# A change to a kernel

A Trainium2 kernel in Tile for eight cores. Each change is traced through the code before it is run; then its result is given, and at the end why.

## The inputs

From the reference program:

~~~python
kernel_name = 'mk_prb_d1_jaxref_r8_8cc22e'
~~~

The reference program's inputs, by name, type and shape, before any split over the cores:

~~~text
L0_attn_x: bfloat16 [32, 256, 128]
L0_attn_Wq: bfloat16 [128, 128]
L0_attn_Wk: bfloat16 [128, 128]
L0_attn_Wv: bfloat16 [128, 256]
L0_attn_Wg: bfloat16 [128, 256]
L0_attn_Wgk: bfloat16 [128, 4]
L0_attn_bgk: bfloat16 [4]
L0_attn_Wo: bfloat16 [256, 128]
L0_attn_gnorm_w: bfloat16 [64]
L0_ffn_gate_w: bfloat16 [128, 8]
L0_ffn_w1: bfloat16 [8, 128, 512]
L0_ffn_b1: bfloat16 [8, 512]
L0_ffn_w2: bfloat16 [8, 512, 128]
L0_ffn_b2: bfloat16 [8, 128]
~~~

## The kernel

This version passes the check below.

~~~python
import ml_dtypes
import numpy as np
from concourse import mybir, bass
from concourse.libnrt import (TRN2_NUM_CORES_PER_NODE, PhysicalAddress,
                              get_dma_mask_from_physical, logical_to_physical_core_id)
from concourse.kernels.custom_comms.operand import DstId, remote_transfer
BF = mybir.dt.bfloat16
F16 = mybir.dt.float16
F32 = mybir.dt.float32
I32 = mybir.dt.int32
U16 = mybir.dt.uint16
ACTF = mybir.ActivationFunctionType
ALU = mybir.AluOpType
AX = mybir.AxisListType
ENG = mybir.EngineType
NB = 4
NJ = 8
CAP = 192
NSLOT = 8 * CAP
BIG = 1e30
GROUPS = [(0, 4), (4, 8)]
ORDER = """
wu.0 wu.3 wu.2 wu.4 bn.2 wu.5 bn.1 ag.2 bn.4 xr.0 bn.6 bn.3 wu.1 ag.1 bn.0 xt.0:A bn.5 xr.1 ag.0 bn.7 ag.4
wu.6 ag.3 ag.7 ag.5 ln.0 ag.6 s16 xt.1:V cg ln.1 le.0 gh le.1 wu.7 nmr.0 gh2 xn.0:A xn.2:P wu.8 nmr.1 xn.3:V
lg xn.5:V xn.7:A xn.4:P xn.1:V tn.1 xn.6:V cc tn.0 ch xe.1:A tn.3 c5:V ch1 tn.2 xe.0:A vp.1 xe.3:V xe.2:A gk.0
ch2 qp.0 ve.1:A z.0 w0:P vp.0 ch3 z2.0 gk.1 ch5 kp.0 ge.0 ch4 qe.0 z.1 qp.1 ve.0:V vp.3 gf.0 ke.0:A rk z2.1
gg.0 ve.3:V kp.1 gm.1.1:P ge.1 qe.1 dec.0.1 ke.1:V gm.1.0:P gf.1 deb.0.2 D.0.1 gg.1 wo:V gm.2.1:P w1 dec.2.1
sl D.0.2 w2 sl1 dec.3.1 gm.2.0:P w3 D.2.1 sl2 mk:V fv dec.1.0 sl3 gm.3.0:P D.3.1 dec.2.2 c0 ra sc.0.1 ra2
D.1.0 mk1:P c1 ra1 dec.3.0 rc:P bq deb.0.0 D.2.2 gm.3.1:P dm.1.0:V D.3.0 iv c4 c2 dm.2.2:P D.0.0 dec.3.2 i0
sc.1.1 dm.3.0:P D.3.2 dec.1.2 P.0.2 ir wu.9 D.1.2 P.0.3 dec.2.0 dm.3.2:P dec.1.1 D.2.0 i1 dm.1.2:P sc.1.0
D.1.1 fm wu.10 dm.2.0:V ga.1 gp.1 fi gp.0 P.1.1 if vp.2 P.1.2 hp.4.0 ve.2:A ga.0 hp.6.0 P.1.0 gl.4.0 sc.2.0
P.1.3 hu.7.1 P.2.0 o.1 P.2.1 hu.0.1 ov.1:V gb.0.1.0 sc.3.1 gb.0.1.1 P.3.3 gb.7.1.1 sq.1:P sc.0.0 gl.6.0 P.3.2
hp.2.0 gb.7.1.0 P.0.0 hp.0.0 gl.2.0 P.0.1 ms.1 hu.3.1 gl.0.0 sc.3.0 rq.1 gb.3.1.1 hu.2.1 rr.1 P.3.1 o.0
gb.3.1.0 gb.2.1.0 P.3.0 hu.1.1 gb.2.1.1 hu.3.0 hu.1.0 ov.0:V gb.1.1.1 o.3 gb.1.0.1 rb.1 gb.1.0.0 sq.0:P ov.3:V
gb.1.1.0 hu.5.1 yd.0 gb.3.0.0 on.1 gb.5.1.1 hu.5.0 gb.5.1.0 ms.0 sq.3:V yd.1 gb.3.0.1 rq.0 gb.5.0.1 ms.3 rr.0
hu.4.1 ye.0:V gb.5.0.0 hu.6.1 gb.4.1.0 hu.7.0 rq.3 yd.2 gb.6.1.0 gb.6.1.1 sc.2.1 gb.7.0.1 yd.3 rr.3 gb.7.0.0
P.2.2 gb.4.1.1 rb.0 ye.1:V si.0 yd.6 P.2.3 yd.4 on.0 yg.0.1 o.2 yd.5 ov.2:V si.1 yd.7 yg.0.0 ye.2:A og.0:V
rb.3 og.1:V ye.3:A wx.0 sq.2:V gp.2 yg.1.0 w.0 on.3 si.2 ms.2 wx.1 gp.3 rq.2 we.0:A w.1 si.3 wx.2 rr.2 yt.0
we.1:A yt.1 em.0.1 wx.3 em.0.0 em.1.0 em.1.1 yg.1.1 og.3:V rb.2 w.3 on.2 we.3:A yt.3 og.2:V yt.2 em.3.0 w.2
em.3.1 we.2:A em.2.0 em.2.1
"""
def input_shard_spec():
    return {"L0_attn_x": (("core_a", "core_b", "hbm"), None, None)}
def _routes(node):
    table = {}
    for lg in range(TRN2_NUM_CORES_PER_NODE):
        ps = logical_to_physical_core_id(lg, node, trn_type="TRN2")
        p0 = logical_to_physical_core_id(lg - lg % 8, node, trn_type="TRN2")
        table[ps] = (lg % 8, p0, get_dma_mask_from_physical(ps, p0))
    return table
def _bf_consts():
    i = np.arange(128)
    u, t = i[:, None], i[None, :]
    parts = {
        "ident": np.eye(128),
        "cm": np.eye(128) - 1.0 / 128.0,
        "lt": (u < t) * 1.0,
        "gt": (u > t) * 1.0,
        "le": (u <= t) * 1.0,
        "nle": (u <= t) * -1.0,
        "bigi": -BIG * np.eye(128),
        "blk": ((u // 64) == (t // 64)) / 64.0,
        "sel16": ((u % 16) == (t % 16)) * 1.0,
        "ec": (i[:, None] == 0) * CAP * np.tile(np.arange(8), 8)[None, :],
    }
    off, cols = {}, []
    n = 0
    for k, v in parts.items():
        off[k] = (n, v.shape[1])
        n += v.shape[1]
        cols.append(v)
    return np.concatenate(cols, 1).astype(ml_dtypes.bfloat16), off
def _f_consts():
    p = np.arange(128)[:, None]
    jj = np.arange(8)[None, :]
    e = np.arange(8)
    parts = {
        "tok": 256.0 * (jj // 2) + 2 * p + (jj % 2),
        "tie": np.tile(8.0 - e, 8)[None, :].repeat(128, 0),
        "q16": np.arange(16)[None, :].repeat(128, 0),
        "c96": 16.0 * np.arange(96)[None, :].repeat(128, 0),
        "g8": (p // 16 == np.arange(8)[None, :]) * 1.0,
    }
    off, cols = {}, []
    n = 0
    for k, v in parts.items():
        off[k] = (n, v.shape[1])
        n += v.shape[1]
        cols.append(v.astype(np.float32))
    return np.ascontiguousarray(np.concatenate(cols, 1).astype(np.float32)), off
def kernel(tc, ins, outs):
    nc = tc.nc
    out = outs[0]
    x = ins["L0_attn_x"]
    bf_np, bf_off = _bf_consts()
    f_np, f_off = _f_consts()
    bf_tab = nc.inline_tensor(bf_np, name="bf_tab")
    NA = 384
    f_tab = nc.inline_tensor(f_np, name="f_tab")
    V, S, P, T = nc.vector, nc.scalar, nc.gpsimd, nc.tensor
    mm = nc.tensor.matmul
    with tc.sbuf_pool(name="sb", bufs=1) as sb, \
            tc.psum_pool(name="ps", bufs=2) as pp, \
            tc.manual_schedule(engines={ENG.PE, ENG.Activation, ENG.DVE, ENG.Pool}):
        def ps(shape, dt, name):
            return pp.tile(shape, dt, name=name, tag="ps", bufs=8)
        def sbt(shape, dt, name):
            return sb.tile(shape, dt, name=name)
        def bc(ap, n):
            return ap.unsqueeze(2).to_broadcast([128, ap.shape[1], n])
        xt = sbt([128, NB, 2, 128], BF, "xt")
        cb = sbt([128, bf_np.shape[1]], BF, "cb")
        cf = sbt([128, f_np.shape[1]], F32, "cf")
        def C(k):
            o, n = bf_off[k]
            return cb[:, o:o + n]
        def CF(k):
            o, n = f_off[k]
            return cf[:, o:o + n]
        def ldx(eng, b):
            eng.dma_start(out=xt[:, b], in_=x[b].rearrange("(p j) d -> p j d", j=2))
        gw = sbt([128, 8], BF, "gw")
        wq = sbt([128, 128], BF, "wq")
        wk_ = sbt([128, 128], BF, "wk_")
        wv = sbt([128, 256], BF, "wv")
        wg = sbt([128, 256], BF, "wg")
        wgk = sbt([128, 4], BF, "wgk")
        wo = sbt([128, 2, 128], BF, "wo")
        bgk = sbt([128, 4], F32, "bgk")
        gn = sbt([128, 1], F32, "gn")
        b1p = sbt([128, 512], BF, "b1p")
        b2p = sbt([128, 128], BF, "b2p")
        b1c = sbt([128, 8, 4], BF, "b1c")
        b1f = sbt([128, 8, 4], F32, "b1f")
        w1 = sbt([128, 8, 512], BF, "w1")
        w2 = sbt([128, 8, 4, 128], BF, "w2")
        ones = sbt([128, 128], BF, "ones")
        epsc = sbt([128, 1], F32, "epsc")
        aq = sbt([128, NJ, 128], F16, "aq")
        sel16 = sbt([128, 128], F16, "sel16")
        P.memset(epsc[:], 1e-5)
        wz = sbt([128, 512], BF, "wz")
        V.memset(wz[:], 0.0)
        V.memset(b1p[:], 0.0)
        V.memset(b2p[:], 0.0)
        P.memset(ones[:], 1.0)
        V.memset(aq[:], 0.0)
        xv = x.rearrange("b (p j) d -> p b (j d)", j=2)
        xtv = xt[:].rearrange("p b j d -> p b (j d)")
        nc.sync.dma_start(out=xtv[:, 0:2], in_=xv[:, 0:2])
        S.dma_start(out=xtv[:, 2:4], in_=xv[:, 2:4])
        nc.sync.dma_start(out=cb[:, 0:NA], in_=bf_tab[:, 0:NA])
        S.dma_start(out=wgk[:], in_=ins["L0_attn_Wgk"][:, :])
        S.preload_act_table_set("natural_log_exp_and_others")
        P.dma_start(out=bgk[:], in_=ins["L0_attn_bgk"][:].partition_broadcast(128))
        nc.sync.dma_start(out=wq[:], in_=ins["L0_attn_Wq"][:, :])
        nc.sync.dma_start(out=wk_[:], in_=ins["L0_attn_Wk"][:, :])
        nc.sync.dma_start(out=cb[:, NA:], in_=bf_tab[:, NA:])
        nc.sync.dma_start(out=wv[:], in_=ins["L0_attn_Wv"][:, :])
        P.dma_start(out=gw[:], in_=ins["L0_ffn_gate_w"][:, :])
        for hh in range(2):
            P.dma_start(out=gn[64 * hh:64 * hh + 64, :],
                              in_=ins["L0_attn_gnorm_w"].rearrange("(p o) -> p o", o=1))
        nc.sync.dma_start(out=cf[:], in_=f_tab[:, :])
        nc.sync.dma_start(out=wg[:], in_=ins["L0_attn_Wg"][:, :])
        nc.sync.dma_start(out=b1c[:], in_=ins["L0_ffn_b1"].rearrange("e (f c) -> f e c", c=4))
        nc.sync.dma_start(out=wo[:], in_=ins["L0_attn_Wo"].rearrange("(c p) d -> p c d", p=128))
        nc.sync.dma_start(out=b1p[0:8, :], in_=ins["L0_ffn_b1"][:, :])
        nc.sync.dma_start(out=b2p[0:8, :], in_=ins["L0_ffn_b2"][:, :])
        for q in range(2):
            s = slice(4 * q, 4 * q + 4)
            nc.sync.dma_start(out=w1[:, s], in_=ins["L0_ffn_w1"][s].rearrange("e d f -> d e f"))
            nc.sync.dma_start(out=w2[:, s], in_=ins["L0_ffn_w2"][s].rearrange("e (p c) d -> p e c d", c=4))
        recv = sbt([128, 8, NB, 256], BF, "recv")
        xn = sbt([128, NJ, 128], BF, "xn")
        xnT = sbt([128, NB, 256], BF, "xnT")
        xnf = xnT[:].rearrange("p a b -> p (a b)")
        xT = sbt([128, NJ, 128], BF, "xT")
        st = sbt([128, NJ, 6], F32, "st")
        mv = sbt([128, NJ, 2], F32, "mv")
        rstd = sbt([128, NJ], F32, "rstd")
        lnv = sbt([128, NJ], F32, "lnv")
        nmr = sbt([128, NJ], F32, "nmr")
        ghi = sbt([128, 8], BF, "ghi")
        glo = sbt([128, 8], BF, "glo")
        gb = sbt([128, NB, 2, 4], BF, "gb")
        gm = sbt([128, NB, 2, 4, 128], BF, "gm")
        qT = sbt([128, 1024], BF, "qT")
        kT = sbt([128, 1024], BF, "kT")
        v = sbt([128, 8, 256], BF, "v")
        dd = sbt([128, NB, 3, 4, 128], BF, "dd")
        pm = sbt([128, NB, 4, 384], BF, "pm")
        osv = sbt([128, NB, 2, 256], BF, "osv")
        sq = sbt([128, NB, 2, 256], BF, "sq")
        rs = sbt([128, NB, 2, 2, 2], BF, "rs")
        rl = sbt([128, NB, 8], F32, "rl")
        nhalf = sbt([128, 8], F32, "nhalf")
        mk0 = sbt([128, NJ, 8], F32, "mk0")
        wsb = sbt([128, NB, 2, 128], F32, "wsb")
        mk = sbt([128, NJ, 8], BF, "mk")
        mb = sbt([128, 512], F32, "mb")
        fvb = sbt([128, 1], BF, "fvb")
        flag = sbt([128, 1], I32, "flag")
        hF = sbt([128, 4, 512], BF, "hF")
        P.memset(nhalf[:], -0.5)
        lm = sbt([128, NJ, 8], F32, "lm")
        sc = sbt([128, NJ, 8], F32, "sc")
        mx = sbt([128, NJ], F32, "mx")
        m2 = sbt([128, NJ], F32, "m2")
        oh = sbt([128, NJ, 8], BF, "oh")
        ohf = oh[:].rearrange("p a b -> p (a b)")
        lim = sbt([128, NJ], F32, "lim")
        rke = sbt([128, NJ, 8], F32, "rke")
        pos = sbt([128, NJ], F32, "pos")
        ovf = sbt([128, NJ], F32, "ovf")
        posi = sbt([128, NJ], I32, "posi")
        pq = sbt([128, NJ], I32, "pq")
        pc = sbt([128, NJ], F16, "pc")
        c16 = sbt([128, 96, NJ], F16, "c16")
        bq = sbt([128, 96, NJ], F16, "bq")
        inv0 = sbt([128, 96], F16, "inv0")
        inv = sbt([128, 96], U16, "inv")
        xsT = sbt([128, NSLOT], BF, "xsT")
        ssum = sbt([128, NJ], F32, "ssum")
        ew = sbt([128, NJ], F32, "ew")
        b2T = sbt([128, 8], F32, "b2T")
        wos = sbt([128, 2, 128], BF, "wos")
        pg = sbt([128, NJ, 8], F16, "pg")
        hT = sbt([128, 8, 4, CAP], BF, "hT")
        sg = sbt([128, NB, 2, 256], BF, "sg")
        groups = GROUPS
        ytg = [sbt([128, (hi - lo) * CAP + 2], BF, f"yT{lo}") for lo, hi in groups]
        cmg = sbt([128, 2, 66], U16, "cmg")
        off16 = sbt([128, 2 * 64], F16, "off16")
        yg = [[sbt([128, 520], BF, f"yg{g}{hf}") for hf in range(2)] for g in range(len(groups))]
        P.memset(cmg[:], 0)
        P.memset(off16[:], 0.0)
        for g, (lo, hi) in enumerate(groups):
            P.memset(off16[0:16, 64 * g:64 * g + 64], float(1 - lo * CAP))
            P.memset(ytg[g][:, 0:1], 0.0)
            P.memset(ytg[g][:, (hi - lo) * CAP + 1:(hi - lo) * CAP + 2], 0.0)
        bank = {}
        VP = {"P": P, "V": V, "": V}
        def evac(eng, out, in_):
            (S.copy if eng == "A" else V.tensor_copy)(out=out, in_=in_)
        def f_wu(eng, i):
            if i == 0:
                bank["wu"] = ps([128, 512], F32, "wu")
            mm(bank["wu"][:], lhsT=wz[:, 0:128], rhs=wz[:], start=True, stop=True)
        def f_bn(eng, jj):
            V.bn_stats(out=st[:, jj, :], in_=xt[:, jj // 2, jj % 2, :])
        def f_ag(eng, jj):
            V.bn_aggr(out=mv[:, jj, :], in_=st[:, jj, :])
        def f_ln(eng, q):
            js = slice(4 * q, 4 * q + 4)
            S.activation(out=lnv[:, js], in_=mv[:, js, 1], func=ACTF.Ln, bias=epsc[:])
        def f_le(eng, q):
            js = slice(4 * q, 4 * q + 4)
            S.activation(out=rstd[:, js], in_=lnv[:, js], func=ACTF.Exp, scale=-0.5)
        def f_nmr(eng, q):
            js = slice(4 * q, 4 * q + 4)
            V.scalar_tensor_tensor(out=nmr[:, js], in0=mv[:, js, 0], scalar=-1.0, in1=rstd[:, js],
                                   op0=ALU.mult, op1=ALU.mult)
        def f_xn(eng, jj):
            xin = xt[:, jj // 2, jj % 2, :]
            if eng == "A":
                S.activation(out=xn[:, jj, :], in_=xin, func=ACTF.Identity,
                             scale=rstd[:, jj:jj + 1], bias=nmr[:, jj:jj + 1])
            else:
                {"P": P, "V": V}[eng].tensor_scalar(out=xn[:, jj, :], in0=xin, scalar1=rstd[:, jj:jj + 1],
                                                    scalar2=nmr[:, jj:jj + 1], op0=ALU.mult, op1=ALU.add)
        def f_tn(eng, b):
            bank["xnp", b] = t = ps([128, 2, 128], BF, "xnp")
            for j in range(2):
                T.transpose(out=t[:, j, :], in_=xn[:, 2 * b + j, :], identity=C("ident"))
        def f_xe(eng, b):
            evac(eng, xnT[:, b, :].rearrange("d (p j) -> d j p", j=2), bank["xnp", b][:])
        zt = [sbt([128, 4, 4], F32, f"z{q}") for q in range(2)]
        zb = [sbt([128, 16], F32, f"za{q}") for q in range(2)]
        def f_gk(eng, q):
            bank["gk", q] = t = ps([128, 4, 4], F32, "gk")
            for i in range(4):
                tt = 4 * q + i
                mm(t[:, i, :], lhsT=xnf[:, 128 * tt:128 * tt + 128], rhs=wgk[:], start=True, stop=True)
        def f_z(eng, q):
            V.tensor_tensor(out=zt[q][:], in0=bank["gk", q][:], in1=bgk[:].unsqueeze(1).to_broadcast([128, 4, 4]),
                            op=ALU.add)
        def f_z2(eng, q):
            zf = zt[q][:].rearrange("p a b -> p (a b)")
            V.scalar_tensor_tensor(out=zb[q][:], in0=zf, scalar=-1.0, in1=zf, op0=ALU.mult, op1=ALU.min)
        def f_ge(eng, q):
            S.activation(out=zb[q][:], in_=zb[q][:], func=ACTF.Exp)
        def f_gf(eng, q):
            S.activation(out=zb[q][:], in_=zb[q][:], func=ACTF.Ln, bias=1.0)
        def f_gg(eng, q):
            V.scalar_tensor_tensor(out=gb[:, 2 * q:2 * q + 2].rearrange("p b t h -> p (b t h)"),
                                   in0=zt[q][:].rearrange("p a h -> p (a h)"), scalar=0.0, in1=zb[q][:],
                                   op0=ALU.min, op1=ALU.subtract)
        def f_gm(eng, b, t):
            if eng == "P":
                P.affine_select(out=gm[:, b, t], in_=bc(gb[:, b, t], 128), pattern=[[0, 4], [1, 128]],
                                compare_op=ALU.is_ge, fill=0.0, base=0, channel_multiplier=-1)
            else:
                V.tensor_tensor(out=gm[:, b, t], in0=C("le").unsqueeze(1).to_broadcast([128, 4, 128]),
                                in1=bc(gb[:, b, t], 128), op=ALU.mult)
        def cum(t, b, tile, start):
            for h in range(4):
                mm(t[:, h, :], lhsT=gb[:, b, tile, h:h + 1].to_broadcast([128, 128]), rhs=C("le"),
                   start=start and h == 0, stop=h == 3, skip_group_check=True)
        def gts(t):
            mm(t[:], lhsT=C("bigi"), rhs=C("gt").unsqueeze(1).to_broadcast([128, 4, 128]), start=True, stop=False,
               skip_group_check=True)
        def f_dec(eng, b, i):
            bank["d", b, i] = t = ps([128, 4, 128], F32, "d")
            if i == 1:
                mm(t[:], lhsT=C("gt"), rhs=bc(gb[:, b, 0], 128), start=True, stop=False, skip_group_check=True)
                cum(t, b, 1, False)
            else:
                mm(t[:], lhsT=C("gt"), rhs=gm[:, b, i // 2], start=True, stop=True)
        def f_dek(eng, b, i):
            bank["d", b, i] = t = ps([128, 4, 128], F32, "d")
            gts(t)
            mm(t[:], lhsT=C("gt"), rhs=gm[:, b, i // 2], start=False, stop=True, skip_group_check=True)
        def f_deb(eng, b, i):
            bank["d", b, i] = t = ps([128, 4, 128], F32, "d")
            gts(t)
            mm(t[:], lhsT=C("nle"), rhs=bc(gb[:, b, i // 2], 128), start=False, stop=False, skip_group_check=True)
            cum(t, b, i // 2, False)
        def f_D(eng, b, i):
            S.activation(out=dd[:, b, i], in_=bank["d", b, i][:], func=ACTF.Exp, scale=1.0 / 16.0)
        def f_dm(eng, b, i):
            if eng == "P":
                P.affine_select(out=dd[:, b, i], in_=dd[:, b, i], pattern=[[0, 4], [1, 128]],
                                compare_op=ALU.is_ge, fill=0.0, base=0, channel_multiplier=-1)
            else:
                V.tensor_tensor(out=dd[:, b, i], in0=dd[:, b, i],
                                in1=C("le").unsqueeze(1).to_broadcast([128, 4, 128]), op=ALU.mult)
        def f_qp(eng, q):
            bank["q", q] = t = ps([128, 512], F32, "q")
            mm(t[:], lhsT=wq[:], rhs=xnf[:, 512 * q:512 * q + 512], start=True, stop=True)
        def f_qe(eng, q):
            S.activation(out=qT[:, 512 * q:512 * q + 512], in_=bank["q", q][:], func=ACTF.Copy,
                         scale=float(32 ** -0.5))
        def f_kp(eng, q):
            bank["k", q] = t = ps([128, 512], F32, "k")
            mm(t[:], lhsT=wk_[:], rhs=xnf[:, 512 * q:512 * q + 512], start=True, stop=True)
        def f_ke(eng, q):
            evac(eng, kT[:, 512 * q:512 * q + 512], bank["k", q][:])
        def f_vp(eng, b):
            bank["v", b] = t = ps([128, 2, 256], F32, "v")
            for i in range(2):
                tt = 2 * b + i
                mm(t[:, i, :], lhsT=xnf[:, 128 * tt:128 * tt + 128], rhs=wv[:], start=True, stop=True)
        def f_ve(eng, b):
            evac(eng, v[:, 2 * b:2 * b + 2, :], bank["v", b][:])
        def f_sc(eng, b, pr):
            t0, t1 = 256 * b, 256 * b + 128
            ts = [ps([128, 384], F32, "a") for _ in range(2)]
            for c0, kk, n in ((0, t0, 256), (256, t1, 128)):
                for i in range(2):
                    hp = slice(64 * pr + 32 * i, 64 * pr + 32 * i + 32)
                    mm(ts[i][:, c0:c0 + n], lhsT=kT[hp, kk:kk + 128], rhs=qT[hp, kk:kk + n], start=True, stop=True)
            for i in range(2):
                bank["a", b, 2 * pr + i] = ts[i]
        def f_P(eng, b, h):
            V.tensor_tensor(out=pm[:, b, h].rearrange("s (i t) -> s i t", i=3),
                            in0=bank["a", b, h][:].rearrange("s (i t) -> s i t", i=3), in1=dd[:, b, :, h, :],
                            op=ALU.mult)
        def f_o(eng, b):
            bank["o", b] = t = ps([128, 2, 256], F32, "o")
            for pr in range(2):
                for h in (2 * pr, 2 * pr + 1):
                    m = 64 * (h % 2)
                    mm(t[m:m + 64, pr, :], lhsT=v[:, 2 * b, 64 * h:64 * h + 64], rhs=pm[:, b, h, 0:256],
                       start=True, stop=False, skip_group_check=True)
                for h in (2 * pr, 2 * pr + 1):
                    m = 64 * (h % 2)
                    mm(t[m:m + 64, pr, 128:256], lhsT=v[:, 2 * b + 1, 64 * h:64 * h + 64],
                       rhs=pm[:, b, h, 256:384], start=False, stop=True, skip_group_check=True)
        def f_ov(eng, b):
            evac(eng, osv[:, b], bank["o", b][:])
        def f_sq(eng, b):
            if eng == "A":
                S.activation(out=sq[:, b], in_=osv[:, b], func=ACTF.Square)
            else:
                VP[eng].tensor_tensor(out=sq[:, b], in0=osv[:, b], in1=osv[:, b], op=ALU.mult)
        def f_ms(eng, b):
            bank["m", b] = t = ps([128, 2, 2, 2], F32, "m")
            for i in range(2):
                for c in range(2):
                    mm(t[:, i, c, :], lhsT=sq[:, b, c, 128 * i:128 * i + 128], rhs=C("blk")[:, 0:128:64],
                       start=True, stop=True)
        def f_rq(eng, b):
            V.tensor_scalar(out=rl[:, b], in0=bank["m", b][:].rearrange("p a b c -> p (a b c)"), scalar1=1e-5,
                            scalar2=None, op0=ALU.add)
        def f_rr(eng, b):
            P.tensor_tensor(out=rs[:, b].rearrange("p a b c -> p (a b c)"), in0=rl[:, b], in1=nhalf[:], op=ALU.pow)
        def f_rl(eng, b):
            S.activation(out=rl[:, b], in_=bank["m", b][:].rearrange("p a b c -> p (a b c)"), func=ACTF.Ln,
                         bias=epsc[:])
        def f_ra_(eng, b):
            S.activation(out=rs[:, b].rearrange("p a b c -> p (a b c)"), in_=rl[:, b], func=ACTF.Exp, scale=-0.5)
        def f_rb(eng, b):
            bank["r", b] = t = ps([128, 2, 256], F32, "r")
            for j in range(2):
                for c in range(2):
                    for i in range(2):
                        mm(t[64 * i:64 * i + 64, c, 128 * j:128 * j + 128],
                           lhsT=rs[:, b, j, c, i:i + 1].to_broadcast([128, 64]), rhs=C("ident"), start=True, stop=True)
        def f_on(eng, b):
            V.tensor_tensor(out=osv[:, b], in0=osv[:, b], in1=bank["r", b][:], op=ALU.mult)
        def f_xr(eng, q):
            bank["xr", q] = t = ps([128, 4, 128], BF, "xr")
            for i in range(4):
                jj = 4 * q + i
                T.transpose(out=t[:, i, :], in_=xt[:, jj // 2, jj % 2, :], identity=C("ident"))
        def f_xt(eng, q):
            evac(eng, xT[:, 4 * q:4 * q + 4, :], bank["xr", q][:])
        def f_cg(eng):
            bank["cg"] = t = ps([128, 8], F32, "cg")
            mm(t[:], lhsT=C("cm"), rhs=gw[:], start=True, stop=True)
        def f_gh(eng):
            V.tensor_copy(out=ghi[:], in_=bank["cg"][:])
        def f_gh2(eng):
            V.tensor_tensor(out=glo[:], in0=bank["cg"][:], in1=ghi[:], op=ALU.subtract)
        def f_lg(eng):
            bank["lg"] = t = ps([128, NJ, 8], F32, "lg")
            for jj in range(NJ):
                mm(t[:, jj, :], lhsT=xT[:, jj, :], rhs=ghi[:], start=True, stop=False)
                mm(t[:, jj, :], lhsT=xT[:, jj, :], rhs=glo[:], start=False, stop=True)
        def f_ch(eng):
            V.tensor_reduce(out=mx[:], in_=bank["lg"][:], axis=AX.X, op=ALU.max)
        def f_ch1(eng):
            V.tensor_tensor(out=lm[:], in0=bank["lg"][:], in1=bc(mx[:], 8), op=ALU.subtract)
        def f_ch2(eng):
            V.scalar_tensor_tensor(out=sc[:].rearrange("p a b -> p (a b)"), in0=lm[:].rearrange("p a b -> p (a b)"),
                                   scalar=0.0, in1=CF("tie"), op0=ALU.is_equal, op1=ALU.mult)
        def f_ch3(eng):
            V.tensor_reduce(out=m2[:], in_=sc[:], axis=AX.X, op=ALU.max)
        def f_ch4(eng):
            V.tensor_tensor(out=oh[:], in0=sc[:], in1=bc(m2[:], 8), op=ALU.is_equal)
        def f_ch5(eng):
            V.tensor_scalar(out=lim[:], in0=m2[:], scalar1=float(-CAP), scalar2=float(9 * CAP), op0=ALU.mult,
                            op1=ALU.add)
        def f_rk(eng):
            bank["rk"] = t = ps([128, NJ * 8], F32, "rk")
            mm(t[:], lhsT=C("lt"), rhs=ohf, start=True, stop=False, skip_group_check=True)
            for k in range(1, NJ):
                mm(t[:, 8 * k:], lhsT=ones[:], rhs=ohf[:, 0:64 - 8 * k], start=False, stop=False,
                   skip_group_check=True)
            mm(t[:], lhsT=ones[:], rhs=C("ec"), start=False, stop=True, skip_group_check=True)
        def f_sl(eng):
            V.tensor_tensor(out=rke[:], in0=bank["rk"][:].rearrange("p (a b) -> p a b", b=8), in1=oh[:], op=ALU.mult)
        def f_sl1(eng):
            V.tensor_reduce(out=pos[:], in_=rke[:], axis=AX.X, op=ALU.add)
        def f_sl2(eng):
            V.tensor_tensor(out=ovf[:], in0=pos[:], in1=lim[:], op=ALU.is_ge)
        def f_sl3(eng):
            V.scalar_tensor_tensor(out=posi[:], in0=ovf[:], scalar=4096.0, in1=pos[:], op0=ALU.mult, op1=ALU.add)
        aqs = aq[:, :, 0:16]
        def f_ra(eng):
            V.tensor_scalar(out=pq[:], in0=posi[:], scalar1=15, scalar2=None, op0=ALU.bitwise_and)
        def f_ra1(eng):
            V.tensor_tensor(out=pc[:], in0=posi[:], in1=pq[:], op=ALU.subtract)
        def f_ra2(eng):
            VP[eng].tensor_tensor(out=aqs, in0=CF("q16").unsqueeze(1).to_broadcast([128, NJ, 16]), in1=bc(pq[:], 16),
                                  op=ALU.is_equal)
        def f_cc(eng):
            P.tensor_copy(out=c16[:], in_=CF("c96").unsqueeze(2).to_broadcast([128, 96, NJ]))
        def f_s16(eng):
            P.tensor_copy(out=sel16[:], in_=C("sel16"))
        def f_bq(eng):
            V.tensor_tensor(out=bq[:], in0=c16[:], in1=pc[:].unsqueeze(1).to_broadcast([128, 96, NJ]),
                            op=ALU.is_equal)
        def f_rc(eng):
            VP[eng].tensor_tensor(out=aqs, in0=aqs, in1=bc(CF("tok"), 16), op=ALU.mult)
        def f_iv(eng):
            bank["iv"] = t = ps([128, 96], F32, "iv")
            for jj in range(NJ):
                mm(t[:], lhsT=aq[:, jj, :], rhs=bq[:, :, jj], start=(jj == 0), stop=(jj == NJ - 1))
        def f_i0(eng):
            V.tensor_copy(out=inv0[:], in_=bank["iv"][:])
        def f_ir(eng):
            bank["ir"] = t = ps([128, 96], F32, "ir")
            mm(t[:], lhsT=sel16[:], rhs=inv0[:], start=True, stop=True)
        def f_i1(eng):
            V.tensor_copy(out=inv[:], in_=bank["ir"][:])
        def f_ga(eng, q):
            P.indirect_copy(xsT[:, 768 * q:768 * q + 768], xnf, inv[:, 48 * q:48 * q + 48], True)
        def f_w0(eng):
            VP[eng].tensor_tensor(out=lm[:], in0=lm[:], in1=bc(rstd[:], 8), op=ALU.mult)
        def f_w1(eng):
            S.activation(out=lm[:], in_=lm[:], func=ACTF.Exp)
        def f_w2(eng):
            V.tensor_reduce(out=ssum[:], in_=lm[:], axis=AX.X, op=ALU.add)
        def f_w3(eng):
            V.reciprocal(out=ew[:], in_=ssum[:])
        def f_wo(eng):
            VP[eng].tensor_scalar(out=wos[:], in0=wo[:], scalar1=gn[:], scalar2=None, op0=ALU.mult)
        def f_mk(eng):
            VP[eng].tensor_tensor(out=mk0[:], in0=oh[:], in1=bc(ew[:], 8), op=ALU.mult)
        def f_mk1(eng):
            VP[eng].tensor_tensor(out=mk[:], in0=mk0[:], in1=bc(ovf[:], 8), op=ALU.mult)
        def f_fv(eng):
            V.tensor_reduce(out=fvb[:], in_=ovf[:], axis=AX.X, op=ALU.max)
        def f_fm(eng):
            bank["F0"] = t = ps([128, 512], F32, "F0")
            mm(t[:, 0:1], lhsT=ones[:], rhs=fvb[:], start=True, stop=True)
        def f_fi(eng):
            V.tensor_scalar(out=flag[:], in0=bank["F0"][:, 0:1], scalar1=1.0, scalar2=None, op0=ALU.min)
        def f_if(eng):
            n = nc.values_load(flag[0:1, 0:1], min_val=0, max_val=1,
                               skip_runtime_bounds_check_because="the flag is min(count, 1)")
            h_ps, y_ps = bank["F0"], ps([128, 512], F32, "F1")
            with tc.If(n > 0, preferred_fallthrough_block=False):
                with tc.For_i(0, 8) as e:
                    for hf in range(2):
                        for k in range(4):
                            mm(y_ps[:, 128 * k:128 * k + 128],
                               lhsT=mk[:, 4 * hf + k, bass.ds(e, 1)].to_broadcast([128, 128]), rhs=C("ident"),
                               start=True, stop=True)
                        V.tensor_copy(out=mb[:], in_=y_ps[:])
                        for c in range(4):
                            mm(h_ps[:], lhsT=w1[:, bass.ds(e, 1), :].rearrange("d o (f c) -> d (o c) f", c=4)[:, c, :],
                               rhs=xnf[:, 512 * hf:512 * hf + 512], start=True, stop=True)
                            S.activation(out=hF[:, c, :], in_=h_ps[:], func=ACTF.Gelu,
                                         bias=b1f[:, bass.ds(e, 1), c:c + 1].rearrange("p o c -> p (o c)"))
                        for c in range(4):
                            mm(y_ps[:], lhsT=w2[:, bass.ds(e, 1), c, :].rearrange("p o d -> p (o d)"), rhs=hF[:, c, :],
                               start=(c == 0), stop=(c == 3))
                        mbv = mb[:].rearrange("d (k t) -> d k t", k=4)
                        for bb in range(2):
                            V.scalar_tensor_tensor(
                                out=mbv[:, 2 * bb:2 * bb + 2, :],
                                in0=y_ps[:].rearrange("d (b p j) -> d b j p", b=2, j=2)[:, bb], scalar=b2T[:, bass.ds(e, 1)],
                                in1=mbv[:, 2 * bb:2 * bb + 2, :], op0=ALU.add, op1=ALU.mult)
                        V.tensor_tensor(out=xT[:, 4 * hf:4 * hf + 4, :], in0=xT[:, 4 * hf:4 * hf + 4, :], in1=mbv,
                                        op=ALU.add)
            S.preload_act_table_set("gelu_and_others")
        def f_c0(eng):
            VP[eng].tensor_tensor(out=pg[:], in0=CF("g8").unsqueeze(1).to_broadcast([128, NJ, 8]),
                                  in1=bc(posi[:], 8), op=ALU.mult)
        def f_c1(eng):
            bank["cm"] = t = ps([128, 192], F32, "cm")
            tg = t[:, 0:128].rearrange("p (g s) -> p g s", g=2)
            for g in range(2):
                mm(tg[:, g, :], lhsT=sel16[:], rhs=pg[:].rearrange("p a b -> p (a b)"), start=(g == 0), stop=False,
                   skip_group_check=True)
            mm(t[:, 0:128], lhsT=sel16[:], rhs=off16[:], start=False, stop=True, skip_group_check=True)
            mm(t[:, 128:136], lhsT=b2p[:], rhs=C("ident")[:, 0:8], start=True, stop=True, skip_group_check=True)
        def f_c2(eng):
            V.tensor_scalar(out=cmg[:, :, 0:64], in0=bank["cm"][:, 0:128].rearrange("p (g s) -> p g s", g=2),
                            scalar1=0.0, scalar2=float(4 * CAP + 1), op0=ALU.max, op1=ALU.min)
        def f_c4(eng):
            V.tensor_copy(out=b2T[:], in_=bank["cm"][:, 128:136])
        def f_c5(eng):
            VP[eng].tensor_copy(out=b1f[:], in_=b1c[:])
        def f_hp(eng, e, q, bias=True):
            bank["h", e, q] = t = ps([128, 2, 256], F32, "h")
            for i in range(2):
                c = 2 * q + i
                if bias:
                    mm(t[:, i, 0:CAP], lhsT=b1p[:].rearrange("r (f c) -> r c f", c=4)[:, c, :],
                       rhs=C("ident")[:, e:e + 1].to_broadcast([128, CAP]), start=True, stop=False)
                mm(t[:, i, 0:CAP], lhsT=w1[:, e, :].rearrange("d (f c) -> d c f", c=4)[:, c, :],
                   rhs=xsT[:, CAP * e:CAP * e + CAP], start=not bias, stop=True)
        def f_hu(eng, e, q):
            f_hp(eng, e, q, False)
        def f_gl(eng, e, q):
            S.activation(out=hT[:, e, 2 * q:2 * q + 2, :], in_=bank["h", e, q][:, :, 0:CAP], func=ACTF.Gelu)
        def f_gb(eng, e, q, i):
            c = 2 * q + i
            S.activation(out=hT[:, e, c, :], in_=bank["h", e, q][:, i, 0:CAP], func=ACTF.Gelu, bias=b1f[:, e, c:c + 1])
        def f_yd(eng, e):
            if e % 2 == 0:
                bank["y", e // 2] = ps([128, 2, CAP], F32, "y")
            y = bank["y", e // 2][:, e % 2, :]
            mm(y, lhsT=b2p[:], rhs=C("ident")[:, e:e + 1].to_broadcast([128, CAP]), start=True, stop=False)
            for c in range(4):
                mm(y, lhsT=w2[:, e, c, :], rhs=hT[:, e, c, :], start=False, stop=(c == 3))
        def f_ye(eng, p):
            g, r = p // 2, 1 + 2 * CAP * (p % 2)
            evac(eng, ytg[g][:, r:r + 2 * CAP], bank["y", p][:].rearrange("p a b -> p (a b)"))
        def f_yg(eng, g, hf):
            P.indirect_copy(yg[g][hf][:, 0:516], ytg[g][:], cmg[:, g, 32 * hf:32 * hf + 33], True)
        def f_gp(eng, b):
            bank["g", b] = t = ps([128, 2, 256], F32, "g")
            for c in range(2):
                mm(t[:, c, :], lhsT=wg[:, 128 * c:128 * c + 128], rhs=xnT[:, b, :], start=True, stop=True)
        def f_si(eng, b):
            S.activation(out=sg[:, b], in_=bank["g", b][:], func=ACTF.Silu)
        def f_og(eng, b):
            VP[eng].tensor_tensor(out=osv[:, b], in0=osv[:, b], in1=sg[:, b], op=ALU.mult)
        def f_wx(eng, b):
            bank["w", b] = t = ps([128, 2, 128], F32, "w")
            for j in range(2):
                mm(t[:, j, :], lhsT=xT[:, 2 * b + j, :], rhs=C("ident"), start=(j == 0), stop=False,
                   skip_group_check=True)
        def f_w(eng, b):
            for j in range(2):
                for c in range(2):
                    mm(bank["w", b][:, j, :], lhsT=osv[:, b, c, :].rearrange("f (p j) -> f j p", j=2)[:, j, :],
                       rhs=wos[:, c, :], start=False, stop=(c == 1), skip_group_check=True)
        def f_yt(eng, b):
            bank["yt", b] = t = ps([128, 2, 128], F32, "yt")
            n = len(groups)
            for j in range(2):
                o = 256 * (b % 2) + 128 * j
                for g in range(n):
                    mm(t[:, j, :], lhsT=yg[g][b // 2][:, o:o + 128], rhs=C("ident"), start=(g == 0), stop=(g == n - 1))
        def f_we(eng, b):
            evac(eng, wsb[:, b], bank["w", b][:])
        def f_em(eng, b, j):
            jj = 2 * b + j
            V.scalar_tensor_tensor(out=recv[:, 0, b, 128 * j:128 * j + 128], in0=bank["yt", b][:, j, :],
                                   scalar=ew[:, jj:jj + 1], in1=wsb[:, b, j, :], op0=ALU.mult, op1=ALU.add)
        ops = {k[2:]: fn for k, fn in locals().items() if k.startswith("f_") and callable(fn)}
        for item in ORDER.split():
            name, _, eng = item.partition(":")
            parts = name.split(".")
            ops[parts[0]](eng, *[int(i) for i in parts[1:]])
        same = _routes(0) == _routes(1)
        ov = out.rearrange("(r b) (p j) d -> b p r (j d)", b=NB, j=2)
        seq = sorted(range(NB), key=lambda b: max(ORDER.find(f"em.{b}.{j}") for j in range(2)))
        with tc.collective(replica_groups=[list(range(8))], shared_outs=[recv[:, 1:8]], sems=NB) as cc:
            for arm in tc.SwitchCoreId([ENG.Pool, ENG.SP], n=TRN2_NUM_CORES_PER_NODE if same else 512):
                rt = _routes(arm.node_id_4 & 1)
                rank, p0, mask = rt[arm.pa.phys]
                if rank == 0:
                    cc.wait_entry_barrier(synchronizes=[recv[:, 1:8, bb] for bb in range(NB)])
                    tot = sum(bin(m).count("1") for (r, p, m) in rt.values() if p == arm.pa.phys and r != 0)
                    for b in seq:
                        nc.sync.dma_start(out=ov[b, :, 0], in_=recv[:, 0, b])
                        cc.wait_inc(cc.sems[b], tot, acquire=[recv[:, 1:8, b]])
                        nc.sync.dma_start(out=ov[b, :, 1:8], in_=recv[:, 1:8, b])
                else:
                    pa = PhysicalAddress.from_phys(p0)
                    for b in seq:
                        cc.remote_dma_fused([remote_transfer(
                            dst_ids=[DstId(rid=pa.rid, pnc=pa.pnc)], dma_engine_mask=mask,
                            remote_sem=cc.sems[b].sem, src=recv[:, 0, b], dst=recv[:, rank, b])])
~~~

## The check

Each version is built for the chip and then run in the instruction-level simulator with its race detector on. The run must end, and the outputs must be finite and agree with the reference within bounds. A version can fail by a data race, a semaphore race, a deadlock, NaN or inf, wrong values, a read of memory that it has not written, or a refusal by the build. The simulator fills memory that was never written with NaN and refuses most reads of bytes that still belong to an earlier tile. Tile gives a tile its slot at its first write; tiles of one tag take their slots in the order in which the code first writes them, while other ready work may be reordered; a deadlock over slots is found when the kernel is built.

## Change 1, to the kernel above

~~~diff
--- before.py
+++ after.py
@@ -20,24 +20,23 @@
 BIG = 1e30
 GROUPS = [(0, 4), (4, 8)]
 ORDER = """
-wu.0 wu.3 wu.2 wu.4 bn.2 wu.5 bn.1 ag.2 bn.4 xr.0 bn.6 bn.3 wu.1 ag.1 bn.0 xt.0:A bn.5 xr.1 ag.0 bn.7 ag.4
-wu.6 ag.3 ag.7 ag.5 ln.0 ag.6 s16 xt.1:V cg ln.1 le.0 gh le.1 wu.7 nmr.0 gh2 xn.0:A xn.2:P wu.8 nmr.1 xn.3:V
-lg xn.5:V xn.7:A xn.4:P xn.1:V tn.1 xn.6:V cc tn.0 ch xe.1:A tn.3 c5:V ch1 tn.2 xe.0:A vp.1 xe.3:V xe.2:A gk.0
-ch2 qp.0 ve.1:A z.0 w0:P vp.0 ch3 z2.0 gk.1 ch5 kp.0 ge.0 ch4 qe.0 z.1 qp.1 ve.0:V vp.3 gf.0 ke.0:A rk z2.1
-gg.0 ve.3:V kp.1 gm.1.1:P ge.1 qe.1 dec.0.1 ke.1:V gm.1.0:P gf.1 deb.0.2 D.0.1 gg.1 wo:V gm.2.1:P w1 dec.2.1
-sl D.0.2 w2 sl1 dec.3.1 gm.2.0:P w3 D.2.1 sl2 mk:V fv dec.1.0 sl3 gm.3.0:P D.3.1 dec.2.2 c0 ra sc.0.1 ra2
-D.1.0 mk1:P c1 ra1 dec.3.0 rc:P bq deb.0.0 D.2.2 gm.3.1:P dm.1.0:V D.3.0 iv c4 c2 dm.2.2:P D.0.0 dec.3.2 i0
-sc.1.1 dm.3.0:P D.3.2 dec.1.2 P.0.2 ir wu.9 D.1.2 P.0.3 dec.2.0 dm.3.2:P dec.1.1 D.2.0 i1 dm.1.2:P sc.1.0
-D.1.1 fm wu.10 dm.2.0:V ga.1 gp.1 fi gp.0 P.1.1 if vp.2 P.1.2 hp.4.0 ve.2:A ga.0 hp.6.0 P.1.0 gl.4.0 sc.2.0
-P.1.3 hu.7.1 P.2.0 o.1 P.2.1 hu.0.1 ov.1:V gb.0.1.0 sc.3.1 gb.0.1.1 P.3.3 gb.7.1.1 sq.1:P sc.0.0 gl.6.0 P.3.2
-hp.2.0 gb.7.1.0 P.0.0 hp.0.0 gl.2.0 P.0.1 ms.1 hu.3.1 gl.0.0 sc.3.0 rq.1 gb.3.1.1 hu.2.1 rr.1 P.3.1 o.0
-gb.3.1.0 gb.2.1.0 P.3.0 hu.1.1 gb.2.1.1 hu.3.0 hu.1.0 ov.0:V gb.1.1.1 o.3 gb.1.0.1 rb.1 gb.1.0.0 sq.0:P ov.3:V
-gb.1.1.0 hu.5.1 yd.0 gb.3.0.0 on.1 gb.5.1.1 hu.5.0 gb.5.1.0 ms.0 sq.3:V yd.1 gb.3.0.1 rq.0 gb.5.0.1 ms.3 rr.0
-hu.4.1 ye.0:V gb.5.0.0 hu.6.1 gb.4.1.0 hu.7.0 rq.3 yd.2 gb.6.1.0 gb.6.1.1 sc.2.1 gb.7.0.1 yd.3 rr.3 gb.7.0.0
-P.2.2 gb.4.1.1 rb.0 ye.1:V si.0 yd.6 P.2.3 yd.4 on.0 yg.0.1 o.2 yd.5 ov.2:V si.1 yd.7 yg.0.0 ye.2:A og.0:V
-rb.3 og.1:V ye.3:A wx.0 sq.2:V gp.2 yg.1.0 w.0 on.3 si.2 ms.2 wx.1 gp.3 rq.2 we.0:A w.1 si.3 wx.2 rr.2 yt.0
-we.1:A yt.1 em.0.1 wx.3 em.0.0 em.1.0 em.1.1 yg.1.1 og.3:V rb.2 w.3 on.2 we.3:A yt.3 og.2:V yt.2 em.3.0 w.2
-em.3.1 we.2:A em.2.0 em.2.1
+wu.0 wu.1 wu.3 wu.4 bn.2 wu.2 bn.3 bn.7 wu.5 bn.5 bn.6 xr.0 ag.5 ag.2 bn.4 cg bn.1 wu.6 xt.0:A ag.4 bn.0 xr.1
+ag.1 gh ag.0 ag.3 s16 ag.7 ag.6 ln.0 gh2 ln.1 xt.1:V le.0 wu.7 le.1 nmr.0 lg nmr.1 xn.3:P xn.1:A xn.0:V xn.2:V
+wu.8 xn.5:A cc xn.6:V tn.0 tn.1 xn.4:V wu.10 xe.0:A ch tn.2 xn.7:V xe.1:A vp.0 c5:P ch1 xe.2:A tn.3 qp.0 ch2
+ve.0:A xe.3:V gk.0 vp.2 w0:P kp.0 z.0 ch3 w1 gk.1 z2.0 ve.2:A kn.1 ch4 gp.2 ke.0:V rk ge.0 qe.0 vp.1 sl qp.1
+gf.0 z.1 ve.1:A sl1 sc.0 z2.1 gg.0 w2 gm.1.0:P eq.0 ge.1 ch5 qe.1 w3 deb.0.0 sl2 mk:V sl3 gm.1.1:P gf.1 mk1:V
+ee.0 ra fv deb.0.1 ra2 D.0.0 gg.1 qs.0:V gm.3.1:P gm.2.0:V eq.1 dec.1.1 D.0.1 gm.3.0:P gm.2.1:V wu.9 ee.1
+dec.3.1 rc:P ra1 D.1.1 P.0.1 dec.3.0 qs.1:P dec.2.1 D.3.1 kn.0 bq dm.1.1:P vp.3 D.3.0 kp.1 wo:V P.0.0 dm.3.1:P
+ve.3:A iv D.2.1 ks.0 dm.3.0:P fm dec.2.0 fi ke.1:A i0 S.0 dm.2.1:P c0 ks.1 ir dec.1.0 D.2.0 c1 i1 S.1 ga.1
+se.0:A c2 sc.3 D.1.0 dm.2.0:V o.0 c4 se.1:A P.3.0 if ov.0:A hp.6.0 dm.1.0:P hp.4.0 sq.0:V gl.6.0 P.3.1 ga.0
+sc.2 ms.0 hp.7.0 P.2.0 o.3 rq.0 P.2.1 hu.6.1 gl.7.0 rr.0 hp.0.0 gb.6.1.0 ov.3:V hp.1.0 gb.6.1.1 hp.2.0 gl.4.0
+sq.3:V hp.3.0 gl.1.0 gl.2.0 ms.3 yd.6 rq.3 gl.3.0 rr.3 hu.0.1 gl.0.0 o.2 gb.0.1.0 hu.1.1 gb.0.1.1 sc.1 ov.2:V
+gb.1.1.1 yd.0 gb.1.1.0 P.1.1 sq.2:A hu.3.1 yd.1 P.1.0 gb.3.1.0 ms.2 gb.3.1.1 hu.2.1 ye.0:V hp.5.0 gb.2.1.0
+rq.2 o.1 rr.2 gl.5.0 hu.7.1 gb.2.1.1 wx.0 ov.1:V hu.4.1 gb.7.1.1 yd.2 gb.7.1.0 sq.1:V gb.4.1.1 hu.5.1 yd.7
+gb.5.1.1 ms.1 gb.5.1.0 rb.2 ye.3:A rq.1 yd.3 rr.1 on.2 gb.4.1.0 wx.2 si.2 wx.1 yd.4 ye.1:V rb.0 yd.5 yg.0.1
+on.0 rb.1 ye.2:A gp.3 og.2:V rb.3 on.1 si.3 yg.1.1 gp.1 gp.0 on.3 si.1 w.2 wx.3 si.0 we.2:V yg.1.0 yt.2 og.3:V
+yt.3 em.2.1 w.3 em.2.0 og.0:V yg.0.0 we.3:A og.1:V w.0 em.3.0 w.1 we.0:A em.3.1 we.1:V yt.1 yt.0 em.1.0 em.0.1
+em.0.0 em.1.1
 """
 def input_shard_spec():
     return {"L0_attn_x": (("core_a", "core_b", "hbm"), None, None)}
@@ -188,8 +187,12 @@
         qT = sbt([128, 1024], BF, "qT")
         kT = sbt([128, 1024], BF, "kT")
         v = sbt([128, 8, 256], BF, "v")
-        dd = sbt([128, NB, 3, 4, 128], BF, "dd")
-        pm = sbt([128, NB, 4, 384], BF, "pm")
+        dd = sbt([128, NB, 2, 4, 128], BF, "dd")
+        eqs = sbt([128, 2, 264], BF, "eqs")
+        ks = sbt([128, NB, 128], BF, "ks")
+        qs = sbt([128, NB, 128], BF, "qs")
+        ss = sbt([128, NB, 64], BF, "ss")
+        pm = sbt([128, NB, 4, 256], BF, "pm")
         osv = sbt([128, NB, 2, 256], BF, "osv")
         sq = sbt([128, NB, 2, 256], BF, "sq")
         rs = sbt([128, NB, 2, 2, 2], BF, "rs")
@@ -312,20 +315,16 @@
                skip_group_check=True)
         def f_dec(eng, b, i):
             bank["d", b, i] = t = ps([128, 4, 128], F32, "d")
-            if i == 1:
-                mm(t[:], lhsT=C("gt"), rhs=bc(gb[:, b, 0], 128), start=True, stop=False, skip_group_check=True)
-                cum(t, b, 1, False)
-            else:
-                mm(t[:], lhsT=C("gt"), rhs=gm[:, b, i // 2], start=True, stop=True)
+            mm(t[:], lhsT=C("gt"), rhs=gm[:, b, i], start=True, stop=True)
         def f_dek(eng, b, i):
             bank["d", b, i] = t = ps([128, 4, 128], F32, "d")
             gts(t)
-            mm(t[:], lhsT=C("gt"), rhs=gm[:, b, i // 2], start=False, stop=True, skip_group_check=True)
+            mm(t[:], lhsT=C("gt"), rhs=gm[:, b, i], start=False, stop=True, skip_group_check=True)
         def f_deb(eng, b, i):
             bank["d", b, i] = t = ps([128, 4, 128], F32, "d")
             gts(t)
-            mm(t[:], lhsT=C("nle"), rhs=bc(gb[:, b, i // 2], 128), start=False, stop=False, skip_group_check=True)
-            cum(t, b, i // 2, False)
+            mm(t[:], lhsT=C("nle"), rhs=bc(gb[:, b, i], 128), start=False, stop=False, skip_group_check=True)
+            cum(t, b, i, False)
         def f_D(eng, b, i):
             S.activation(out=dd[:, b, i], in_=bank["d", b, i][:], func=ACTF.Exp, scale=1.0 / 16.0)
         def f_dm(eng, b, i):
@@ -353,30 +352,62 @@
                 mm(t[:, i, :], lhsT=xnf[:, 128 * tt:128 * tt + 128], rhs=wv[:], start=True, stop=True)
         def f_ve(eng, b):
             evac(eng, v[:, 2 * b:2 * b + 2, :], bank["v", b][:])
-        def f_sc(eng, b, pr):
-            t0, t1 = 256 * b, 256 * b + 128
-            ts = [ps([128, 384], F32, "a") for _ in range(2)]
-            for c0, kk, n in ((0, t0, 256), (256, t1, 128)):
-                for i in range(2):
-                    hp = slice(64 * pr + 32 * i, 64 * pr + 32 * i + 32)
-                    mm(ts[i][:, c0:c0 + n], lhsT=kT[hp, kk:kk + 128], rhs=qT[hp, kk:kk + n], start=True, stop=True)
+        def f_kn(eng, q):
+            bank["kn", q] = t = ps([128, 2, 128], F32, "kn")
             for i in range(2):
-                bank["a", b, 2 * pr + i] = ts[i]
-        def f_P(eng, b, h):
-            V.tensor_tensor(out=pm[:, b, h].rearrange("s (i t) -> s i t", i=3),
-                            in0=bank["a", b, h][:].rearrange("s (i t) -> s i t", i=3), in1=dd[:, b, :, h, :],
-                            op=ALU.mult)
+                tt = 4 * q + 2 * i
+                mm(t[:, i, :], lhsT=xnf[:, 128 * tt:128 * tt + 128], rhs=wk_[:], start=True, stop=True)
+        def f_eq(eng, q):
+            bank["eq", q] = t = ps([128, 264], F32, "eq")
+            for i in range(2):
+                for h in range(4):
+                    mm(t[32 * h:32 * h + 32, 128 * i:128 * i + 128],
+                       lhsT=gb[:, 2 * q + i, 1, h:h + 1].to_broadcast([128, 32]), rhs=C("le"), start=True, stop=True)
+            mm(t[:, 256:264], lhsT=C("gt"), rhs=gb[:, 2 * q:2 * q + 2, 0, :], start=True, stop=True)
+        def f_ee(eng, q):
+            S.activation(out=eqs[:, q], in_=bank["eq", q][:], func=ACTF.Exp, scale=1.0 / 16.0)
+        def f_ks(eng, q):
+            V.tensor_tensor(out=ks[:, 2 * q:2 * q + 2].rearrange("p b (h d) -> p (b h) d", h=4),
+                            in0=bank["kn", q][:].rearrange("p b (h d) -> p (b h) d", h=4),
+                            in1=bc(eqs[:, q, 256:264], 32), op=ALU.mult)
+        def f_qs(eng, q):
+            VP[eng].tensor_tensor(out=qs[:, 2 * q:2 * q + 2],
+                                  in0=qT[:, 512 * q:512 * q + 512].rearrange("p (b i t) -> p b i t", b=2, i=2)[:, :, 1, :],
+                                  in1=eqs[:, q, 0:256].rearrange("p (b t) -> p b t", b=2), op=ALU.mult)
+        def f_S(eng, q):
+            bank["S", q] = t = ps([128, 2, 64], F32, "S")
+            for i in range(2):
+                b = 2 * q + i
+                for h in range(4):
+                    mm(t[32 * h:32 * h + 32, i, :], lhsT=ks[:, b, 32 * h:32 * h + 32],
+                       rhs=v[:, 2 * b, 64 * h:64 * h + 64], start=True, stop=True)
+        def f_se(eng, q):
+            evac(eng, ss[:, 2 * q:2 * q + 2], bank["S", q][:])
+        def f_sc(eng, b):
+            ts = [ps([128, 2, 2, 128], F32, "a") for _ in range(2)]
+            for pr in range(2):
+                for t in range(2):
+                    k0 = 256 * b + 128 * t
+                    for i in range(2):
+                        hp = slice(64 * pr + 32 * i, 64 * pr + 32 * i + 32)
+                        mm(ts[i][:, t, pr, :], lhsT=kT[hp, k0:k0 + 128], rhs=qT[hp, k0:k0 + 128], start=True, stop=True)
+            for i in range(2):
+                bank["a", b, i] = ts[i]
+        def f_P(eng, b, i):
+            V.tensor_tensor(out=pm[:, b, i::2, :].rearrange("s h (t n) -> s t h n", t=2),
+                            in0=bank["a", b, i][:], in1=dd[:, b, :, i::2, :], op=ALU.mult)
         def f_o(eng, b):
             bank["o", b] = t = ps([128, 2, 256], F32, "o")
             for pr in range(2):
+                for i in range(2):
+                    for h in (2 * pr, 2 * pr + 1):
+                        m = 64 * (h % 2)
+                        mm(t[m:m + 64, pr, 128 * i:128 * i + 128], lhsT=v[:, 2 * b + i, 64 * h:64 * h + 64],
+                           rhs=pm[:, b, h, 128 * i:128 * i + 128], start=True, stop=(i == 0), skip_group_check=True)
                 for h in (2 * pr, 2 * pr + 1):
                     m = 64 * (h % 2)
-                    mm(t[m:m + 64, pr, :], lhsT=v[:, 2 * b, 64 * h:64 * h + 64], rhs=pm[:, b, h, 0:256],
-                       start=True, stop=False, skip_group_check=True)
-                for h in (2 * pr, 2 * pr + 1):
-                    m = 64 * (h % 2)
-                    mm(t[m:m + 64, pr, 128:256], lhsT=v[:, 2 * b + 1, 64 * h:64 * h + 64],
-                       rhs=pm[:, b, h, 256:384], start=False, stop=True, skip_group_check=True)
+                    mm(t[m:m + 64, pr, 128:256], lhsT=ss[32 * h:32 * h + 32, b, :],
+                       rhs=qs[32 * h:32 * h + 32, b, :], start=False, stop=True, skip_group_check=True)
         def f_ov(eng, b):
             evac(eng, osv[:, b], bank["o", b][:])
         def f_sq(eng, b):
~~~

### Trace

1. The diff, hunk by hunk.
- `ORDER`: rewritten. It drops the third block (`.2`) of `dec/deb/D`, adds `kn eq ee ks qs S se`, and `sc` loses its pair index.
- Buffers: `dd` goes from 3 blocks to 2 and `pm` from 384 to 256 columns. New are `eqs [128,2,264]`, `ks` and `qs [128,4,128]`, and `ss [128,4,64]`.
- `f_dec/f_dek/f_deb`: index `i//2` becomes `i`, and the `i == 1` cross-block arm goes.
- New `f_kn f_eq f_ee f_ks f_qs f_S f_se`: PSUM tiles `kn`, `eq`, `S` under tag `ps`.
- `f_sc`: two tiles `[128,2,2,128]` per batch. `f_P`: heads `i::2`. `f_o`: two local blocks plus a state term.

2. Space. Per partition `dd` loses 4·4·128·2 = 4096 bytes and `pm` loses 4·4·128·2 = 4096. Added are 1056 + 1024 + 1024 + 512 = 3616. SBUF use falls.

3. Mathematics of the cross block. `f_eq` computes, for rows 32h..32h+31, the sum of `gb[u, b, 1, h]` over u ≤ t (`C("le")`), and in columns 256..263 the sum of `gb[u, b, 0, h]` over u > s (`C("gt")`). With scale 1/16 and Exp, their product is the decay from s in block 0 to t in block 1, which the removed `i == 1` arm gave. Column 256 + 4i + h matches `bc(eqs[:, q, 256:264], 32)` against `(b h) d`. `f_kn` takes tt = 4q + 2i: 0, 2 for q=0 and 4, 6 for q=1, which are the first blocks of batches 2q+i. `f_qs` takes block 1 of `p (b i t)`. `f_S` uses `v[:, 2 * b]`, again block 0. The factors agree.

4. Indices of `f_sc`/`f_P`. `ts[i][:, t, pr, :]` holds head 2pr+i, since `hp` starts at 64pr+32i. `pm[:, b, i::2, :]` as `s t h n` and `dd[:, b, :, i::2, :]` are both [128,2,2,128] with the same head order. For i=1, pr=1 this is head 3 on partitions 96..127. Three free dims per operand fits the three 3-D patterns that the Trainium skill gives for this op.

5. Accumulation bits in `f_o`. Tile `o` is 2·256·4 = 2048 bytes, one bank. For pr=0: i=0 h=0 starts on partitions 0..63, h=1 on 64..127, then i=1 restarts both, clearing bits and setting columns 128..255. The state matmul with `start=False` then meets set bits and adds. Columns 0..127 keep data. pr=1 clears bits again, but pr=0 is finished. The Trainium skill's PSUM page says first_mm clears bits, not data, so the sums stand. In `eq` every matmul is a single start/stop group, so the last start with columns 256..263 loses nothing.

6. Row tiles: can two TensorE writes collide? In `f_sc`, tile `ts[0]` receives row tile 0 (pr=0) and row tile 64 (pr=1), both over all 128 partitions. The order is R0→A, R32→B, R0→A, R32→B, R64→A, R96→B, and so on. The third and fifth write one bank and the same quadrants from different row tiles, with only the fourth between. The Trainium skill's PSUM page warns that different row tiles must not access one bank at the same time, while its TensorE page says matmuls start and complete in program order. The removed code gave each row tile its own tile. This is a genuine exposure on silicon. Whether the check's detector orders the two by the TensorE queue is not in the printed lines, so it stays open.

7. Row tiles in `f_o`: state matmuls h=0 (rows 0..31, output 0..63) and h=1 (rows 32..63, output 64..127) share a bank but not a quadrant. Full-K matmuls, which use every row group, stand between h=0 and h=2, two row tiles that write the same bank and quadrants.

8. Operand legality. `ss` and `qs` both start at 32h. Output starts are 0 or 64 in `f_o` and 32h in `eq` and `S`, all allowed starts. `qs.1:P`, `c5:P` and `dm` on GpSimd touch only SBUF. `ks` runs on VectorE with one PSUM input. One point remains: output `t[:, 256:264]` is [128,8] and its rhs `gb[:, 2q:2q+2, 0, :]` is [128,2,4]. Both hold 8 elements, and the builder's shape rule is unseen.

9. Order of the early producers. `kn.1` follows `xe.2`, `xe.3`. `eq.0` follows `gg.0`; `ee.0` precedes `qs.0`, `ks.0`; `eq.1`, `ee.1` precede `qs.1`, `ks.1`. `S.0` needs `ve.0`, `ve.1`; `S.1` needs `ve.2`, `ve.3`; all are earlier. `se.0` precedes `o.0`, and `se.1` precedes `o.3`. `sc.0` follows `qe.0`, `ke.0`; `sc.3` follows `qe.1`, `ke.1`. Writers come first.

10. Masks. Batch 0 uses `deb` for blocks 0 and 1, which carries `gts`. The six other blocks use `dec`, and `dm.1.1 dm.3.1 dm.3.0 dm.2.1 dm.2.0 dm.1.0` all appear after their `D` and before their `P`. No block goes unmasked.

11. Order of the late producers. `c4` precedes `if`; `mk`, `mk1`, `fv`, `fm`, `fi` precede `if`. `ga.1` precedes `hp.6.0`, `ga.0` precedes `hp.0.0`. Each `yd.e` follows its `gl` and both `gb`; even e comes before its odd partner (6,7; 0,1; 2,3; 4,5). `ye.0`, `ye.1` precede `yg.0.1`; `ye.3`, `ye.2` precede `yg.1.1`. Each `w.b` follows `og.b` and `wx.b`, and each `em` follows `yt`, `we`. `wx.0` is after `if`, which may update `xT`.

12. Slots of tag `ps`, eight banks. `wu` lives to `wu.9` and `g2` from `gp.2` to `si.2`. At `sc.0`: wu, kn1, g2, q1 and two `a` make 6; `eq.0` makes 7; `qe.1` frees one, `deb.0.0` makes 7. At `dec.1.1`: wu, kn1, g2, two `a`, d01, eq1, d11 make 8, with D.0.1 next to free one. At `vp.3`: kn1, g2, a00, d30, d21, kn0, v3 make 7. At `sc.3`: g2, F0, d10, cm, S1 and two `a` make 7; `D.1.0` then `o.0` keeps 7. At `if`: g2, F0, a31, o0, F1 make 5. The later part stays near 6. The written order never needs a ninth bank, so no cycle arises.

13. Activation sets. All Ln/Exp work (`ln le ge gf w1 ee D`) ends with `D.1.0`, before `if`. Gelu and Silu come later; loads affect time only.

14. Cross-core code is unchanged; `seq` still finds each `em.b.j`, and every core derives the same order.

15. Weighing. Values, write-before-read order and bank count all close. The riskiest new access is the sharing of one bank by row tiles 0 and 64 in `f_sc`. The line closing it for the simulator is the in-order matmul stream, `for pr in range(2)` outermost with the other bank's matmul between. If the detector treats row tiles as unordered, the failure would be a PSUM bank conflict. Next is the [128,8] against [128,2,4] matmul. The forecast is a pass, with a bank conflict as the main alternative.

Verdict before the run: it passes the check (chance of passing: 66 in 100).

### Result

The version failed with a data race.

~~~text
concourse.bass_interp.WorkerRaceCondition: Worker process crashed during simulation: 1 (exit code 1), 2 (exit code 1), 3 (exit code 1), 4 (exit code 1), 5 (exit code 1), 6 (exit code 1), 7 (exit code 1), 8 (exit code 1)
Worker 1 raised bass_rust.PsumBankConflict: PSUM bank conflict (core 0): PE WRITE(a_386) and the earlier PE WRITE(a_386) both use PSUM bank 2, partitions 0-31, and nothing orders them: the earlier instruction is PE instruction #152 and engine PE is only synchronized with PE instructions through #140. PSUM collision: two Tensor Engine matmuls from different row tiles (stationary operands at SBUF partitions 0 and 64, tiling mode 32x128) write the same PSUM bank quadrant (partitions 0-127 and 0-127) without ordering. The PE array runs different row tiles of one tiling mode concurrently; on trn2 t [cut]
Prior Instruction I-390 :  PE Matmult out=[dt.float32@a_386_set+256:[[512, 128], [1, 128]]] in=[dt.bfloat16@qT_167_set+128:[[1024, 32], [1, 128]], dt.bfloat16@kT_168_set+128:[[1024, 32], [1, 128]]] start_tensor_calc=True stop_tensor_calc=True tile_size=(32, 128) tile_position=(0, 0) ldweights=False  layer=timed_kernel
Current Instruction I-392 :  PE Matmult out=[dt.float32@a_386_set+128:[[512, 128], [1, 128]]] in=[dt.bfloat16@qT_167_set+65536:[[1024, 32], [1, 128]], dt.bfloat16@kT_168_set+65536:[[1024, 32], [1, 128]]] start_tensor_calc=True stop_tensor_calc=True tile_size=(32, 128) tile_position=(64, 0) ldweights=False  layer=timed_kernel
Prior Instruction Traceback:
File "kernel.py", line 652, in kernel
ops[parts[0]](eng, *[int(i) for i in parts[1:]])
File "kernel.py", line 393, in f_sc
mm(ts[i][:, t, pr, :], lhsT=kT[hp, k0:k0 + 128], rhs=qT[hp, k0:k0 + 128], start=True, stop=True)
~~~

## Why change 1 failed

Another version passed the same check. Against the failing version (the hunks that bear on the fault; one other is left out):

~~~diff
--- before.py
+++ after.py
@@ -383,33 +383,35 @@
                        rhs=v[:, 2 * b, 64 * h:64 * h + 64], start=True, stop=True)
         def f_se(eng, q):
             evac(eng, ss[:, 2 * q:2 * q + 2], bank["S", q][:])
-        def f_sc(eng, b):
+        def f_sc(eng, q, pr):
             ts = [ps([128, 2, 2, 128], F32, "a") for _ in range(2)]
-            for pr in range(2):
+            for n in range(2):
                 for t in range(2):
-                    k0 = 256 * b + 128 * t
+                    k0 = 512 * q + 256 * n + 128 * t
                     for i in range(2):
                         hp = slice(64 * pr + 32 * i, 64 * pr + 32 * i + 32)
-                        mm(ts[i][:, t, pr, :], lhsT=kT[hp, k0:k0 + 128], rhs=qT[hp, k0:k0 + 128], start=True, stop=True)
+                        mm(ts[i][:, n, t, :], lhsT=kT[hp, k0:k0 + 128], rhs=qT[hp, k0:k0 + 128], start=True, stop=True)
             for i in range(2):
-                bank["a", b, i] = ts[i]
-        def f_P(eng, b, i):
-            V.tensor_tensor(out=pm[:, b, i::2, :].rearrange("s h (t n) -> s t h n", t=2),
-                            in0=bank["a", b, i][:], in1=dd[:, b, :, i::2, :], op=ALU.mult)
-        def f_o(eng, b):
-            bank["o", b] = t = ps([128, 2, 256], F32, "o")
-            for pr in range(2):
+                bank["a", q, 2 * pr + i] = ts[i]
+        def f_P(eng, q, h):
+            V.tensor_tensor(out=pm[:, 2 * q:2 * q + 2, h, :].rearrange("s b (t n) -> s b t n", t=2),
+                            in0=bank["a", q, h][:], in1=dd[:, 2 * q:2 * q + 2, :, h, :], op=ALU.mult)
+        def f_o(eng, q, pr):
+            bank["o", q, pr] = t = ps([128, 2, 256], F32, "o")
+            hs = (2 * pr, 2 * pr + 1)
+            for n in range(2):
+                b = 2 * q + n
                 for i in range(2):
-                    for h in (2 * pr, 2 * pr + 1):
+                    for h in hs:
                         m = 64 * (h % 2)
-                        mm(t[m:m + 64, pr, 128 * i:128 * i + 128], lhsT=v[:, 2 * b + i, 64 * h:64 * h + 64],
+                        mm(t[m:m + 64, n, 128 * i:128 * i + 128], lhsT=v[:, 2 * b + i, 64 * h:64 * h + 64],
                            rhs=pm[:, b, h, 128 * i:128 * i + 128], start=True, stop=(i == 0), skip_group_check=True)
-                for h in (2 * pr, 2 * pr + 1):
+                for h in hs:
                     m = 64 * (h % 2)
-                    mm(t[m:m + 64, pr, 128:256], lhsT=ss[32 * h:32 * h + 32, b, :],
+                    mm(t[m:m + 64, n, 128:256], lhsT=ss[32 * h:32 * h + 32, b, :],
                        rhs=qs[32 * h:32 * h + 32, b, :], start=False, stop=True, skip_group_check=True)
-        def f_ov(eng, b):
-            evac(eng, osv[:, b], bank["o", b][:])
+        def f_ov(eng, q, pr):
+            evac(eng, osv[:, 2 * q:2 * q + 2, pr, :], bank["o", q, pr][:])
         def f_sq(eng, b):
             if eng == "A":
                 S.activation(out=sq[:, b], in_=osv[:, b], func=ACTF.Square)
~~~

The new `f_sc` puts two row tiles into one PSUM tile. `ts[i][:, t, pr, :]` takes heads i and 2+i, and `hp = slice(64 * pr + 32 * i, ...)` starts at partition 0 for pr=0, i=0 and at 64 for pr=1, i=0. Tile `a_386` is 2·2·128·4 = 2048 bytes, one bank. Matmul order per call is t=0 (rows 0, 32), t=1 (rows 0, 32), then pr=1 (rows 64, 96). I-390 is pr=0, t=1, i=0, at element offset +256, position (0, 0); I-392 is pr=1, t=0, i=0, at +128, position (64, 0). Only one matmul to the other bank lies between, and no semaphore orders them, so the detector reports the pair.

The repair gives `f_sc(eng, q, pr)` a fixed pr per call: `ts[i][:, n, t, :]` receives two batches and two blocks from one row tile. That cures it. The regrouped `f_P`, `f_o` and `f_ov` follow; `f_o` likewise gets one tile per pr.

The deciding rule is in the message and on the Trainium skill's PSUM page: different row tiles may not write one bank × quadrant at once. A chip is harmed too if the writes overlap: error 1004 was measured at ≥4 columns per matmul, and these write 128. This kernel was not run on a chip.

The trace in hindsight. Step 6 found the pair and quoted the warning, then left it open; step 15 closed it with the "in-order matmul stream". That line gives issue order, not separation. The skill's tiling section says row tiles run concurrently, starting about 4 ns apart, and its PSUM page says software must synchronize them, so the printed loop order already decided it. Step 6's own remark that the removed code kept one row tile per PSUM tile pointed the same way: there `pr` was an argument of `f_sc`.

Step 7's exposure was not tested by this result. In the failing `f_o`, h=0/1 and h=2/3 state matmuls share tile `o`, with four full-row local matmuls between; the message does not reach it. The passing version gives each pr its own `o` tile, so those row pairs no longer share one, though rows 0 and 32 (disjoint quadrants) still do. Step 12's individual slot counts are not shown by this result, but its conclusion that no cycle arises held: the build, which finds slot deadlocks, finished and the simulation began.

To carry over. When matmuls with fewer than 128 contraction rows are regrouped, list for each PSUM bank and quadrant the stationary start partitions that write it. Two different row tiles of one tiling mode there need real ordering, since TensorE queue order is not enough.
